# A change to a kernel

A Trainium2 kernel in raw Bass. Each change is traced through the code before it is run; then its result is given, and at the end why.

## The inputs

The reference program's inputs, by name, type and shape:

~~~text
x: float32 [4096, 512]
adj: int32 [4096, 4096]
L0_gnn_Wq: float32 [512, 512]
L0_gnn_bq: float32 [512]
L0_gnn_Wk: float32 [512, 512]
L0_gnn_bk: float32 [512]
L0_gnn_Wv: float32 [512, 512]
L0_gnn_bv: float32 [512]
L0_gnn_Wo: float32 [512, 512]
L0_gnn_bo: float32 [512]
L0_gnn_W1: float32 [2048, 512]
L0_gnn_b1: float32 [2048]
L0_gnn_W2: float32 [512, 2048]
L0_gnn_b2: float32 [512]
L0_gnn_ln1_g: float32 [512]
L0_gnn_ln1_b: float32 [512]
L0_gnn_ln2_g: float32 [512]
L0_gnn_ln2_b: float32 [512]
~~~

## The kernel

This version passes the check below. Parts that the changes do not touch are left out, as marked.

~~~python
import numpy as np
import concourse.bass as bass
from concourse import mybir
from contextlib import ExitStack
F32 = mybir.dt.float32
I32 = mybir.dt.int32
U32 = mybir.dt.uint32
ALU = mybir.AluOpType
ACT = mybir.ActivationFunctionType
AX = mybir.AxisListType
P = 128
N = 4096
D = 512
H = 8
DK = D // H
F = 2048
EPS = 1e-5
SCALE = DK ** -0.5
CD = D // P
CF = F // P
T = N // P
G = 512
NG = N // G
TG = G // P
CK = 4
KEYS = CK * P
MASKED = -8e9
RESET = 1e30
ITEMS = T * (N // KEYS)
TAB_KV, TAB_ADJ, TAB_REL, TAB_ROW, TAB_KEEP, TAB_RST, TAB = 0, 4, 8, 12, 13, 14, 16
def project_qkv(nc, xT, wT, b_q, b_k, b_v, q_tab, kv_tab):
    with ExitStack() as ctx:
        sb = lambda name, shape, dt=F32: ctx.enter_context(nc.sbuf_tensor(f"qkv_{name}", shape, dt))
        sem = lambda name: ctx.enter_context(nc.semaphore(f"qkv_{name}"))
        w = [sb(f"w_{n}", [P, CD, D]) for n in "qkv"]
        bq = sb("bq", [P, CD])
# ... lines 37 to 39 left out
        kv = [sb(f"kv_{b}", [P, TG, 2, D]) for b in range(2)]
        q_ps = ctx.enter_context(nc.psum_tensor("qkv_q_ps", [P, 4, G], F32))
        kv_ps = ctx.enter_context(nc.psum_tensor("qkv_kv_ps", [P, 4, D], F32))
        w_in = sem("w_in")
        x_in = [sem(f"x_in_{b}") for b in range(2)]
        q_out = [sem(f"q_out_{b}") for b in range(2)]
        kv_out = [sem(f"kv_out_{b}") for b in range(2)]
        q_sum, q_done = sem("q_sum"), sem("q_done")
        kv_sum, kv_done = sem("kv_sum"), sem("kv_done")
        block = ctx.enter_context(nc.Block())
        @block.sync
        def _(sp):
            for n in range(3):
                sp.dma_start(w[n][:, :, :], wT[n].rearrange("(c p) o -> p c o", p=P)).then_inc(w_in, 16)
            sp.dma_start(bq[:, :], b_q).then_inc(w_in, 16)
            for n, b in enumerate((b_k, b_v)):
                sp.dma_start(bkv[:, n, :], b.rearrange("(a o) -> a o", a=1).broadcast_to([P, D])).then_inc(w_in, 16)
            def load(g, b):
                sp.dma_start(x[b][:, :, :], xT[:, bass.ds(g * G, G)].rearrange("(c p) n -> p c n", p=P)).then_inc(x_in[b], 16)
            def store(g, b):
                sp.wait_ge(q_done, (g + 1) * CD)
                sp.dma_start(q_tab[bass.ds(g * G, G), :].rearrange("(t p) f -> p t f", p=P),
                             q[b][:, :, :, :].rearrange("p t c q -> p t (c q)")).then_inc(q_out[b], 16)
                sp.wait_ge(kv_done, (g + 1) * 2 * TG)
                sp.dma_start(kv_tab[bass.ds(g * G, G), :].rearrange("(t p) f -> p t f", p=P),
                             kv[b][:, :, :, :].rearrange("p t c q -> p t (c q)")).then_inc(kv_out[b], 16)
            load(0, 0)
            load(1, 1)
            with sp.Fori(0, NG // 2 - 1) as pair:
                g2 = pair * 2
                for b in range(2):
                    store(g2 + b, b)
                    load(g2 + b + 2, b)
            for b in range(2):
                store(NG - 2 + b, b)
            for b in range(2):
                sp.wait_ge(q_out[b], 16 * NG // 2)
                sp.wait_ge(kv_out[b], 16 * NG // 2)
        @block.tensor
        def _(pe):
            pe.wait_ge(w_in, 16 * 6)
            def group(g, b, half):
                pe.wait_ge(x_in[b], half)
                for c in range(CD):
                    if not (isinstance(g, int) and g == 0):
                        pe.wait_ge(q_done, g * CD + c - 3)
                    for i in range(CD):
                        mm = pe.matmul(q_ps[:, c, :], w[0][:, i, c * P:(c + 1) * P], x[b][:, i, :],
                                       start=i == 0, stop=i == CD - 1)
                    mm.then_inc(q_sum, 1)
                for t in range(TG):
                    for n in range(2):
                        at = 2 * t + n
                        if at >= 4 or not (isinstance(g, int) and g == 0):
                            pe.wait_ge(kv_done, g * 2 * TG + at - 3)
                        for i in range(CD):
                            mm = pe.matmul(kv_ps[:, at % 4, :], x[b][:, i, t * P:(t + 1) * P], w[1 + n][:, i, :],
                                           start=i == 0, stop=i == CD - 1)
                        mm.then_inc(kv_sum, 1)
            for b in range(2):
                group(b, b, 16)
            with pe.Fori(1, NG // 2) as pair:
                g2 = pair * 2
                for b in range(2):
                    group(g2 + b, b, g2 * 8 + 16)
        @block.scalar
        def _(act):
            act.wait_ge(w_in, 16 * 6)
            def group(g, b, stored):
                if stored is not None:
                    act.wait_ge(q_out[b], stored)
                for c in range(CD):
                    act.wait_ge(q_sum, g * CD + c + 1)
                    act.activation(q[b][:, :, c, :], q_ps[:, c, :].rearrange("p (t q) -> p t q", q=P),
                                   ACT.Identity, bias=bq[:, c:c + 1]).then_inc(q_done, 1)
            for b in range(2):
                group(b, b, None)
            with act.Fori(1, NG // 2) as pair:
                g2 = pair * 2
                for b in range(2):
                    group(g2 + b, b, g2 * 8)
        @block.vector
        def _(dve):
            dve.wait_ge(w_in, 16 * 6)
            def group(g, b, stored):
                if stored is not None:
                    dve.wait_ge(kv_out[b], stored)
                for at in range(2 * TG):
                    dve.wait_ge(kv_sum, g * 2 * TG + at + 1)
                    dve.tensor_tensor(kv[b][:, at // 2, at % 2, :], kv_ps[:, at % 4, :], bkv[:, at % 2, :],
                                      ALU.add).then_inc(kv_done, 1)
            for b in range(2):
                group(b, b, None)
            with dve.Fori(1, NG // 2) as pair:
                g2 = pair * 2
                for b in range(2):
                    group(g2 + b, b, g2 * 8)
def attend(nc, tab, adj_tab, q_tab, kv_tab, ctx_out, ident_in, iota_in, items):
    with ExitStack() as ctx:
        sb = lambda name, shape, dt=F32: ctx.enter_context(nc.sbuf_tensor(f"att_{name}", shape, dt))
        two = lambda name, shape, dt=F32: [sb(f"{name}_{b}", shape, dt) for b in range(2)]
        ps = lambda name, shape: ctx.enter_context(nc.psum_tensor(f"att_{name}", shape, F32))
        sem = lambda name: ctx.enter_context(nc.semaphore(f"att_{name}"))
        ident = sb("ident", [P, P])
        iota = sb("iota", [P, P])
        item = two("item", [P, TAB], I32)
        kv = two("kv", [P, CK, 2 * D])
        adj = two("adj", [P, CK, P], I32)
        qT = two("qT", [P, CD, P])
        maskT = two("maskT", [P, CK, P])
        mask = two("mask", [P, KEYS])
        kT = two("kT", [P, CD, KEYS])
        s = two("s", [P, H, KEYS])
        NPT = 3
        pT = sb("pT", [P, NPT, CK, P])
        gmax = two("gmax", [P, H])
        mold = sb("mold", [P, H])
        mrun = sb("mrun", [P, H])
# ... lines 158 to 164 left out
        cout = two("cout", [P, D])
        tr_ps = ps("tr_ps", [P, 2, KEYS])
        s_ps = ps("s_ps", [P, 2, KEYS])
        pT_ps = ps("pT_ps", [P, 2, KEYS])
        o_ps = ps("o_ps", [P, 2, D])
        const_in = sem("const_in")
        item_in = [sem(f"item_in_{b}") for b in range(2)]
        kv_in = [sem(f"kv_in_{b}") for b in range(2)]
        adj_in = [sem(f"adj_in_{b}") for b in range(2)]
        q_in = [sem(f"q_in_{b}") for b in range(2)]
        ctx_stored = sem("ctx_stored")
        maskT_done = sem("maskT_done")
        tr_done = sem("tr_done")
        tr_read = sem("tr_read")
        s_done = sem("s_done")
        s_read = sem("s_read")
        stat_done = sem("stat_done")
# ... lines 182 to 185 left out
        pv_done = sem("pv_done")
        o_done = sem("o_done")
        c_done = sem("c_done")
        init = sem("init")
        chain = sem("chain")
        block = ctx.enter_context(nc.Block())
        def known(i, least):
            return isinstance(i, int) and i < least
        def uses(i, b):
            return 16 * (i // 2 + 1) if isinstance(i, int) else (i - b) * 8 + 16
        @block.sync
        def _(sp):
            sp.dma_start(ident[:, :], ident_in).then_inc(const_in, 16)
            sp.dma_start(iota[:, :], iota_in).then_inc(const_in, 16)
            def load(i, b):
                if not known(i, 2):
                    sp.wait_ge(c_done, i - 1)
                    sp.wait_ge(ctx_stored, (i - 1) * 16)
                sp.dma_start(item[b][:, :], tab[bass.ds(i * P, P), :]).then_inc(item_in[b], 16)
            for b in range(2):
                load(b, b)
            with sp.Fori(0, items // 2) as pair:
                i2 = pair * 2
                for b in range(2):
                    load(i2 + b + 2, b)
        @block.gpsimd
        def _(pool):
            def gather(out, src, b, col):
                return pool.indirect_dma_start(out=out, out_offset=None, in_=src,
                                               in_offset=bass.IndirectOffsetOnAxis(ap=item[b][:, col:col + 1].bitcast(U32), axis=0))
            def load(i, b):
                pool.wait_ge(item_in[b], uses(i, b))
                if not known(i, 2):
                    pool.wait_ge(maskT_done, i - 1)
                for c in range(CK):
                    gather(adj[b][:, c, :], adj_tab, b, TAB_ADJ + c).then_inc(adj_in[b], 16)
                if not known(i, 2):
                    pool.wait_ge(s_done, (i - 1) * H)
                gather(qT[b][:, :, :].rearrange("p c q -> p (c q)"), q_tab, b, TAB_ROW).then_inc(q_in[b], 16)
                if not known(i, 2):
                    pool.wait_ge(pv_done, (i - 1) * H)
                for c in range(CK):
                    gather(kv[b][:, c, :], kv_tab, b, TAB_KV + c).then_inc(kv_in[b], 16)
            def store(i, b):
                pool.wait_ge(c_done, i + 1)
                pool.indirect_dma_start(out=ctx_out, out_offset=bass.IndirectOffsetOnAxis(ap=item[b][:, TAB_ROW:TAB_ROW + 1].bitcast(U32), axis=0),
                                        in_=cout[b][:, :], in_offset=None).then_inc(ctx_stored, 16)
                pool.wait_ge(ctx_stored, (i + 1) * 16)
            for b in range(2):
                load(b, b)
            with pool.Fori(0, items // 2) as pair:
                i2 = pair * 2
                for b in range(2):
                    store(i2 + b, b)
                    load(i2 + b + 2, b)
        @block.tensor
        def _(pe):
            pe.wait_ge(const_in, 32)
            def tr(a, b, n):
                at = a * 5 + n
                if n == 0:
                    pe.wait_ge(maskT_done, a + 1)
                if n == 1:
                    pe.wait_ge(kv_in[b], CK * uses(a, b))
                if not (isinstance(at, int) and at < 2):
                    pe.wait_ge(tr_read, at - 1)
                bank = (b + n) % 2
                for c in range(CK):
                    src = maskT[b][:, c, :] if n == 0 else kv[b][:, c, (n - 1) * P:n * P]
                    mm = pe.transpose(tr_ps[:, bank, c * P:(c + 1) * P], src, ident[:, :])
                mm.then_inc(tr_done, 1)
            def scores(a, b, h):
                if h == 0:
                    pe.wait_ge(q_in[b], uses(a, b))
                if h % 2 == 0:
                    pe.wait_ge(tr_read, a * 5 + h // 2 + 2)
                at = a * H + h
                if not (isinstance(at, int) and at < 2):
                    pe.wait_ge(s_read, at - 1)
                r = (h % 2) * DK
                pe.matmul(s_ps[:, h % 2, :], qT[b][r:r + DK, h // 2, :], kT[b][r:r + DK, h // 2, :],
                          start=True, stop=True).then_inc(s_done, 1)
            def probT(i, b, h):
                at = i * H + h
                pe.wait_ge(p_done, at + 1)
                if not (isinstance(at, int) and at < 2):
                    pe.wait_ge(pT_read, at - 1)
                for c in range(CK):
                    mm = pe.transpose(pT_ps[:, h % 2, c * P:(c + 1) * P], s[b][:, h, c * P:(c + 1) * P], ident[:, :])
                mm.then_inc(pT_done, 1)
            def values(i, b, h, slot):
                pe.wait_ge(pT_read, i * H + h + 1)
                if h == 0 and not known(i, 2):
                    pe.wait_ge(o_done, i - 1)
                for c in range(CK):
                    mm = pe.matmul(o_ps[:, b, h * DK:(h + 1) * DK], pT[:, slot, c, :],
                                   kv[b][:, c, D + h * DK:D + (h + 1) * DK], start=c == 0, stop=c == CK - 1)
                mm.then_inc(pv_done, 1)
            def step(i, b):
                for n in range(H + 2):
                    if n < 5:
                        tr(i + 1, 1 - b, n)
                    if n < H:
                        probT(i, b, n)
                    if 1 <= n <= H:
                        values(i, b, n - 1, (n - 1) % 2)
                    if n >= 2:
                        scores(i + 1, 1 - b, n - 2)
# ... lines 294 to 304 left out
        def _(act):
            def tr(a, b, n):
                act.wait_ge(tr_done, a * 5 + n + 1)
                if n == 0 and not known(a, 2):
                    act.wait_ge(s_read, (a - 1) * H)
                if n == 1 and not known(a, 2):
                    act.wait_ge(s_done, (a - 1) * H)
                out = mask[b][:, :] if n == 0 else kT[b][:, n - 1, :]
                act.activation(out, tr_ps[:, (b + n) % 2, :], ACT.Copy).then_inc(tr_read, 1)
            def alphas(a, b, half):
                hs = slice(4 * half, 4 * half + 4)
                act.wait_ge(stat_done, 2 * a + half + 1)
                if half == 0 and not known(a, 2):
                    act.wait_ge(o_done, a - 1)
                act.activation(alpha[b][:, hs], mdiff[b][:, hs], ACT.Exp, scale=SCALE).then_inc(alpha_done, 1)
            def probs(a, b, h):
                if h % 4 == 0:
                    alphas(a, b, h // 4)
                act.activation(s[b][:, h, :], s[b][:, h, :], ACT.Exp, bias=negm[b][:, h:h + 1], scale=SCALE,
                               accum_out=gsum[b][:, h:h + 1]).then_inc(p_done, 1)
            def probT(i, b, h, slot):
                at = i * H + h
                act.wait_ge(pT_done, at + 1)
                if not (isinstance(at, int) and at < 2):
                    act.wait_ge(pv_done, at - 1)
                act.activation(pT[:, slot, :, :].rearrange("p c q -> p (c q)"), pT_ps[:, h % 2, :], ACT.Copy)\
                   .then_inc(pT_read, 1)
            def step(i, b):
                for n in range(H + 2):
                    if n < 4:
                        probs(i, b, 4 + n)
                    if n < 5:
                        tr(i + 1, 1 - b, n)
                    if n < H:
                        probT(i, b, n, n % 2)
                    if n >= 6:
                        probs(i + 1, 1 - b, n - 6)
            for n in range(5):
                tr(0, 0, n)
            for h in range(4):
                probs(0, 0, h)
            for b in range(2):
                step(b, b)
            with act.Fori(1, items // 2) as pair:
                i2 = pair * 2
                for b in range(2):
                    step(i2 + b, b)
        @block.vector
        def _(dve):
            dve.memset(mrun[:, :], 0.0).then_inc(init, 1)
            dve.memset(lrun[:, :], 0.0).then_inc(init, 1)
            dve.memset(orun[:, :, :], 0.0).then_inc(init, 1)
            dve.wait_ge(init, 3)
            dve.wait_ge(const_in, 32)
            STAT, MASKS, MERGE = 4, 5, 6
            LINKS = 2 * STAT + MASKS + MERGE
            def link(ins, at):
                ins.then_inc(chain, 1)
                dve.wait_ge(chain, at)
            def masks(a, b, at):
                dve.wait_ge(adj_in[b], CK * uses(a, b))
                if not known(a, 2):
                    dve.wait_ge(tr_done, (a - 2) * 5 + 1)
                for c in range(CK):
                    dve.scalar_tensor_tensor(maskT[b][:, c, :], iota[:, :], item[b][:, TAB_REL + c:TAB_REL + c + 1].bitcast(F32),
                                             adj[b][:, c, :], op0=ALU.is_equal, op1=ALU.add).then_inc(chain, 1)
                dve.wait_ge(chain, at + CK)
                dve.tensor_scalar(maskT[b][:, :, :], maskT[b][:, :, :], 0.0, MASKED, op0=ALU.is_equal, op1=ALU.mult)\
                   .then_inc(maskT_done, 1)
                dve.wait_ge(maskT_done, a + 1)
            def scores(a, b, h):
                if h == 0:
                    dve.wait_ge(tr_read, a * 5 + 1)
                    if not known(a, 2):
                        dve.wait_ge(pT_done, (a - 1) * H)
                dve.wait_ge(s_done, a * H + h + 1)
                dve.tensor_tensor_reduce(out=s[b][:, h, :], in0=s_ps[:, h % 2, :], in1=mask[b][:, :], scale=1.0,
                                         scalar=-3e38, op0=ALU.add, op1=ALU.max,
                                         accum_out=gmax[b][:, h:h + 1]).then_inc(s_read, 1)
            def stats(a, b, half, at):
                hs = slice(4 * half, 4 * half + 4)
                dve.wait_ge(s_read, a * H + 4 * half + 4)
                if half == 0 and not known(a, 2):
                    dve.wait_ge(p_done, (a - 1) * H)
                link(dve.tensor_scalar(mold[:, hs], mrun[:, hs], item[b][:, TAB_KEEP:TAB_KEEP + 1].bitcast(F32),
                                       item[b][:, TAB_RST:TAB_RST + 1].bitcast(F32), op0=ALU.mult, op1=ALU.add), at + 1)
                link(dve.tensor_tensor(mrun[:, hs], mold[:, hs], gmax[b][:, hs], ALU.max), at + 2)
                link(dve.tensor_tensor(mdiff[b][:, hs], mold[:, hs], mrun[:, hs], ALU.subtract), at + 3)
                link(dve.tensor_scalar(negm[b][:, hs], mrun[:, hs], -SCALE, None, op0=ALU.mult), at + 4)
                dve.sem_inc(stat_done, 1)
            def merge(i, b, at):
                dve.wait_ge(p_done, i * H + H)
                dve.wait_ge(alpha_done, 2 * i + 2)
                link(dve.tensor_tensor(lrun[:, :], lrun[:, :], alpha[b][:, :], ALU.mult), at + 1)
                link(dve.tensor_tensor(lrun[:, :], lrun[:, :], gsum[b][:, :], ALU.add), at + 2)
                link(dve.reciprocal(rinv[:, :], lrun[:, :]), at + 3)
                link(dve.tensor_tensor(orun[:, :, :], orun[:, :, :], alpha[b][:, :].unsqueeze(2).broadcast_to([P, H, DK]),
                                       ALU.mult), at + 4)
                dve.wait_ge(pv_done, i * H + H)
                dve.tensor_tensor(orun[:, :, :], orun[:, :, :], o_ps[:, b, :].rearrange("p (h d) -> p h d", d=DK),
                                  ALU.add).then_inc(o_done, 1)
                dve.wait_ge(o_done, i + 1)
                if not known(i, 2):
                    dve.wait_ge(ctx_stored, (i - 1) * 16)
                dve.tensor_tensor(cout[b][:, :].rearrange("p (h d) -> p h d", d=DK), orun[:, :, :],
                                  rinv[:, :].unsqueeze(2).broadcast_to([P, H, DK]), ALU.mult).then_inc(c_done, 1)
                dve.wait_ge(c_done, i + 1)
            PER = 2 * STAT + CK + 4
            FIRST = 2 * CK + 2 * STAT
            def step(i, b):
                at = i * PER + FIRST
                for n in range(2, H + 2):
                    scores(i + 1, 1 - b, n - 2)
                    if n == 5:
                        stats(i + 1, 1 - b, 0, at)
                stats(i + 1, 1 - b, 1, at + STAT)
                merge(i, b, at + 2 * STAT)
                masks(i + 2, b, at + 2 * STAT + 4)
            dve.wait_ge(item_in[0], 16)
            masks(0, 0, 0)
            masks(1, 1, CK)
            for h in range(H):
                scores(0, 0, h)
            stats(0, 0, 0, 2 * CK)
            stats(0, 0, 1, 2 * CK + STAT)
# ... lines 430 to 435 left out
def feed_forward(nc, x_rows, ctx_rows, woT, w1T, w2T, b_o, b_1, b_2, g_1, be_1, g_2, be_2, ident_in, out):
    with ExitStack() as ctx:
        sb = lambda name, shape, dt=F32: ctx.enter_context(nc.sbuf_tensor(f"ff_{name}", shape, dt))
        sem = lambda name: ctx.enter_context(nc.semaphore(f"ff_{name}"))
        ident = sb("ident", [P, P])
# ... lines 441 to 460 left out
        tr_ps = ctx.enter_context(nc.psum_tensor("ff_tr_ps", [P, 2, G], F32))
        row_ps = ctx.enter_context(nc.psum_tensor("ff_row_ps", [P, 4, D], F32))
        hid_ps = ctx.enter_context(nc.psum_tensor("ff_hid_ps", [P, 2, G], F32))
        w_in = sem("w_in")
        cx_in = [sem(f"cx_in_{b}") for b in range(2)]
        x_in = sem("x_in")
        tr_done, tr_read = sem("tr_done"), sem("tr_read")
        row_done, row_read = sem("row_done"), sem("row_read")
        hid_done, hid_read = sem("hid_done"), sem("hid_read")
        h1_done, ob_done = sem("h1_done"), sem("ob_done")
        var_done, root_done = sem("var_done"), sem("root_done")
        chain = sem("chain")
# ... lines 473 to 475 left out
        first = lambda g: isinstance(g, int) and g == 0
        @block.sync
        def _(sp):
            sp.dma_start(ident[:, :], ident_in).then_inc(w_in, 16)
            sp.dma_start(wo[:, :, :], woT.rearrange("(c p) o -> p c o", p=P)).then_inc(w_in, 16)
            for n, v in enumerate((b_o, g_1, be_1, b_2, g_2, be_2)):
                sp.dma_start(vec[:, n, :], v.rearrange("(a o) -> a o", a=1).broadcast_to([P, D])).then_inc(w_in, 16)
            sp.dma_start(b1[:, :], b_1).then_inc(w_in, 16)
            rows = lambda ap, g: ap[bass.ds(g * G, G), :].rearrange("(t p) f -> p t f", p=P)
            def load(g, b):
                if not (isinstance(g, int) and g < 2):
                    sp.wait_ge(tr_done, (g - 2) * 2 * CD + CD)
                sp.dma_start(cx[b][:, :, :], rows(ctx_rows, g)).then_inc(cx_in[b], 16)
            def load_x(g):
                if not first(g):
                    sp.wait_ge(h1_done, g * TG)
                sp.dma_start(xr[:, :, :], rows(x_rows, g)).then_inc(x_in, 16)
            def store(g):
                sp.wait_ge(ob_done, (g + 1) * TG)
                sp.dma_start(rows(out, g), ob[:, :, :]).then_inc(stored, 16)
            load(0, 0)
            load_x(0)
            sp.dma_start(w1[:, :, :], w1T.rearrange("(c p) o -> p c o", p=P)).then_inc(w_in, 16)
            sp.dma_start(w2[:, :, :], w2T.rearrange("(c p) o -> p c o", p=P)).then_inc(w_in, 16)
            load(1, 1)
            with sp.Fori(0, NG // 2 - 1) as pair:
                g2 = pair * 2
                for b in range(2):
                    load_x(g2 + b + 1)
                    load(g2 + b + 2, b)
                    store(g2 + b)
            load_x(NG - 1)
            store(NG - 2)
            store(NG - 1)
            sp.wait_ge(stored, 16 * NG)
        ROWS = 2 * TG
        def row_at(g, kind, t):
            if kind == 0:
                return t if first(g) else TG + (g - 1) * ROWS + t
            last = isinstance(g, int) and g == NG - 1
            return TG + g * ROWS + (0 if last else TG) + t
        @block.tensor
        def _(pe):
            pe.wait_ge(w_in, 16 * 11)
            def tr(at, src, c):
                if not (isinstance(at, int) and at < 2):
                    pe.wait_ge(tr_read, at - 1)
                for t in range(TG):
                    mm = pe.transpose(tr_ps[:, c % 2, t * P:(t + 1) * P], src[:, t, c * P:(c + 1) * P], ident[:, :])
                mm.then_inc(tr_done, 1)
            def attn_rows(g, b):
                pe.wait_ge(cx_in[b], 16 * (g // 2 + 1) if isinstance(g, int) else (g - b) * 8 + 16)
                for c in range(CD):
                    tr(g * 2 * CD + c, cx[b], c)
                pe.wait_ge(tr_read, g * 2 * CD + CD)
                for t in range(TG):
                    if not (first(g) and t < 2):
                        pe.wait_ge(row_read, row_at(g, 0, t) - 1)
                    for i in range(CD):
                        mm = pe.matmul(row_ps[:, t % 2, :], cxT[:, i, t * P:(t + 1) * P], wo[:, i, :],
                                       start=i == 0, stop=i == CD - 1)
                    mm.then_inc(row_done, 1)
            def hidden(g, b):
                for t in range(TG):
                    pe.wait_ge(h1_done, g * TG + t + 1)
                for c in range(CD):
                    tr(g * 2 * CD + CD + c, h1[b], c)
                pe.wait_ge(tr_read, (g + 1) * 2 * CD)
                for f in range(CF):
                    pe.wait_ge(hid_read, g * CF + f + 1)
                    for i in range(CD):
                        mm = pe.matmul(hid_ps[:, f % 2, :], w1[:, i, f * P:(f + 1) * P], h1T[:, i, :],
                                       start=i == 0, stop=i == CD - 1)
                    mm.then_inc(hid_done, 1)
            def out_rows(g):
                pe.wait_ge(hid_read, (g + 1) * CF + 2)
                for t in range(TG):
                    pe.wait_ge(row_read, row_at(g, 1, t) - 1)
                    for i in range(CF):
                        mm = pe.matmul(row_ps[:, 2 + t % 2, :], hid[:, i, t * P:(t + 1) * P], w2[:, i, :],
                                       start=i == 0, stop=i == CF - 1)
                    mm.then_inc(row_done, 1)
            attn_rows(0, 0)
            with pe.Fori(0, NG // 2 - 1) as pair:
                g2 = pair * 2
                for b in range(2):
                    hidden(g2 + b, b)
                    attn_rows(g2 + b + 1, 1 - b)
                    out_rows(g2 + b)
            hidden(NG - 2, 0)
            attn_rows(NG - 1, 1)
            out_rows(NG - 2)
            hidden(NG - 1, 1)
            out_rows(NG - 1)
        @block.scalar
        def _(act):
            act.wait_ge(w_in, 16 * 11)
            act.wait_ge(eps_set, 1)
            act.sem_inc(hid_read, 2)
            def tr(g, kind, out):
                for c in range(CD):
                    act.wait_ge(tr_done, g * 2 * CD + kind * CD + c + 1)
                    act.activation(out[:, c, :], tr_ps[:, c % 2, :], ACT.Copy).then_inc(tr_read, 1)
            def root(g, kind, t):
                mean_var, rstd = ((mv, rs), (mv2, rs2))[kind]
                act.wait_ge(var_done, row_at(g, kind, t) + 1)
                act.activation(rstd[:, t, :], mean_var[:, t, 1:2], ACT.Sqrt, bias=eps[:, :]).then_inc(root_done, 1)
            def attn_rows(g):
                if isinstance(g, int) and g == 1:
                    act.wait_ge(row_done, TG)
                elif not first(g):
                    act.wait_ge(row_done, TG + (g - 2) * ROWS + TG)
                tr(g, 0, cxT)
                for t in range(TG):
                    root(g, 0, t)
            def out_rows(g):
                for t in range(TG - 1):
                    root(g, 1, t)
            def hidden(g):
                if not first(g):
                    act.wait_ge(hid_done, g * CF)
                tr(g, 1, h1T)
                if not first(g):
                    root(g - 1, 1, TG - 1)
                    act.wait_ge(row_done, TG + g * ROWS)
                for f in range(CF):
                    act.wait_ge(hid_done, g * CF + f + 1)
                    act.activation(hid[:, f, :], hid_ps[:, f % 2, :], ACT.Relu, bias=b1[:, f:f + 1]).then_inc(hid_read, 1)
            attn_rows(0)
            hidden(0)
            attn_rows(1)
            out_rows(0)
            with act.Fori(1, NG - 1) as g:
                hidden(g)
                attn_rows(g + 1)
                out_rows(g)
            hidden(NG - 1)
            out_rows(NG - 1)
            root(NG - 1, 1, TG - 1)
        @block.vector
        def _(dve):
            dve.wait_ge(w_in, 16 * 11)
            dve.memset(eps[:, :], EPS).then_inc(eps_set, 1)
            def norm(at, rows, out, stat, mean_var, rstd, gain, shift, sem_done, root_at):
                def link(ins):
                    nonlocal at
                    at = at + 1
                    ins.then_inc(chain, 1)
                    dve.wait_ge(chain, at)
                link(dve.bn_stats(stat, rows))
                dve.bn_aggr(mean_var, stat).then_inc(var_done, 1)
                dve.wait_ge(root_done, root_at)
                link(dve.reciprocal(rstd, rstd))
                link(dve.tensor_scalar(rows, rows, mean_var[:, 0:1], rstd, op0=ALU.subtract, op1=ALU.mult))
                link(dve.tensor_tensor(rows, rows, vec[:, gain, :], ALU.mult))
                dve.tensor_tensor(out, rows, vec[:, shift, :], ALU.add).then_inc(sem_done, 1)
            CH1 = 6
            def chain_at(g, kind, t):
                base = row_at(g, kind, t)
                return base * CH1
            def attn_rows(g, b):
                dve.wait_ge(x_in, (g + 1) * 16)
                for t in range(TG):
                    at = chain_at(g, 0, t)
                    dve.tensor_tensor(xr[:, t, :], xr[:, t, :], vec[:, BO, :], ALU.add).then_inc(chain, 1)
                    dve.wait_ge(chain, at + 1)
                    dve.wait_ge(row_done, row_at(g, 0, t) + 1)
                    dve.tensor_tensor(xr[:, t, :], xr[:, t, :], row_ps[:, t % 2, :], ALU.add).then_inc(row_read, 1)
                    dve.wait_ge(row_read, row_at(g, 0, t) + 1)
                    if t == 0 and not (isinstance(g, int) and g < 2):
                        dve.wait_ge(tr_done, (g - 1) * 2 * CD)
                    norm(at + 1, xr[:, t, :], h1[b][:, t, :], bn[:, t, :], mv[:, t, :], rs[:, t, :], G1, BE1, h1_done, row_at(g, 0, t) + 1)
                    dve.wait_ge(h1_done, g * TG + t + 1)
                    dve.sem_inc(chain, 1)
            def out_rows(g, b):
                for t in range(TG):
                    at = chain_at(g, 1, t)
                    dve.tensor_tensor(h1[b][:, t, :], h1[b][:, t, :], vec[:, B2, :], ALU.add).then_inc(chain, 1)
                    dve.wait_ge(chain, at + 1)
                    dve.wait_ge(row_done, row_at(g, 1, t) + 1)
                    dve.tensor_tensor(h1[b][:, t, :], h1[b][:, t, :], row_ps[:, 2 + t % 2, :], ALU.add).then_inc(row_read, 1)
                    dve.wait_ge(row_read, row_at(g, 1, t) + 1)
                    if t == 0 and not first(g):
                        dve.wait_ge(stored, g * 16)
                    norm(at + 1, h1[b][:, t, :], ob[:, t, :], bn2[:, t, :], mv2[:, t, :], rs2[:, t, :], G2, BE2, ob_done, row_at(g, 1, t) + 1)
                    dve.sem_inc(chain, 1)
            attn_rows(0, 0)
            with dve.Fori(0, NG // 2 - 1) as pair:
                g2 = pair * 2
                for b in range(2):
                    attn_rows(g2 + b + 1, 1 - b)
                    out_rows(g2 + b, b)
            attn_rows(NG - 1, 1)
            out_rows(NG - 2, 0)
            out_rows(NG - 1, 1)
def layer(nc, a):
    q_tab = nc.dram_tensor("q_tab", [N, D], F32, kind="Internal").ap()
    kv_tab = nc.dram_tensor("kv_tab", [N, 2 * D], F32, kind="Internal").ap()
    ctx_rows = nc.dram_tensor("ctx_rows", [N, D], F32, kind="Internal").ap()
    project_qkv(nc, a["xT"], [a["wqT"], a["wkT"], a["wvT"]], a["bq"], a["bk"], a["bv"], q_tab, kv_tab)
    attend(nc, a["tab"], a["adj_tab"], q_tab, kv_tab, ctx_rows, a["ident"], a["iota"], ITEMS)
    feed_forward(nc, a["x"], ctx_rows, a["woT"], a["w1T"], a["w2T"], a["bo"], a["b1"], a["b2"], a["g1"], a["be1"],
                 a["g2"], a["be2"], a["ident"], a["out"])
def item_table():
    tab = np.zeros((ITEMS + 2, P, TAB), np.int32)
    real = tab.view(np.float32)
    p = np.arange(P)
    for i in range(ITEMS + 2):
        t, g = (i // (N // KEYS), i % (N // KEYS)) if i < ITEMS else (0, 0)
        for c in range(CK):
            col = g * KEYS + c * P + p
            tab[i, :, TAB_KV + c] = col
            tab[i, :, TAB_ADJ + c] = t * N + col
            real[i, :, TAB_REL + c] = col - t * P
        tab[i, :, TAB_ROW] = t * P + p
        real[i, :, TAB_KEEP] = float(g > 0)
        real[i, :, TAB_RST] = 0.0 if g else -RESET
    return tab.reshape(-1, TAB)
def kernel(**inputs):
    import concourse.bacc as bacc
    from concourse.bass_utils import run_bass_kernel_spmd
# ... lines 697 to 708 left out
    arrays["iota"] = np.tile(np.arange(P, dtype=np.float32), (P, 1))
    arrays["tab"] = item_table()
    nc = bacc.Bacc("TRN2", target_bir_lowering=False, num_devices=1)
    args = {k: nc.dram_tensor(f"in_{k}", v.shape, _mybir.dt.from_np(v.dtype), kind="ExternalInput").ap()
            for k, v in arrays.items()}
    args["out"] = nc.dram_tensor("out_rows", [N, D], F32, kind="ExternalOutput").ap()
# ... lines 715 to 718 left out
~~~

## The check

Each version is built for the chip and then run in the instruction-level simulator with its race detector on. The run must end, and the outputs must be finite and agree with the reference within bounds. A version can fail by a data race, a semaphore race, a deadlock, NaN or inf, wrong values, a read of memory that it has not written, or a refusal by the build. The simulator fills memory that was never written with NaN and refuses most reads of bytes that still belong to an earlier tile. The race detector takes semaphore waits and drains, with what follows from them, as order. Queue order serves between TensorE's matmuls and transposes, except in the row-tile case below; on another engine it does not order a compute instruction's write after an earlier compute instruction's read, whatever the distance. It also counts as data races, when nothing orders them, two engines on one PSUM bank and 32-partition quadrant, reads included; two matmuls from different row tiles of one tiling mode into one bank and quadrant; and two Pool instructions in which different Q7 cores both read or both write the same 16 partitions, the cores being counted from each operand's start partition. A wait on an engine's compute instruction covers its earlier compute instructions. Most reads of SBUF or PSUM bytes last written under another tensor's name are refused, padding included.

## Change 1, to the kernel above

~~~diff
--- before.py
+++ after.py
@@ -27,7 +27,11 @@
 MASKED = -8e9
 RESET = 1e30
 ITEMS = T * (N // KEYS)
-TAB_KV, TAB_ADJ, TAB_REL, TAB_ROW, TAB_KEEP, TAB_RST, TAB = 0, 4, 8, 12, 13, 14, 16
+TAB_K, TAB_ADJ, TAB_REL, TAB_Q, TAB_V, TAB_KEEP, TAB_RST, TAB_OUT, TAB = 0, 4, 8, 12, 13, 17, 18, 19, 21
+AHEAD = 3
+def wait_alone(engine, semaphore, value, met):
+    engine.wait_ge(semaphore, value)
+    engine.wait_ge(*met)
 def project_qkv(nc, xT, wT, b_q, b_k, b_v, q_tab, kv_tab):
     with ExitStack() as ctx:
         sb = lambda name, shape, dt=F32: ctx.enter_context(nc.sbuf_tensor(f"qkv_{name}", shape, dt))
@@ -57,12 +61,13 @@
             def load(g, b):
                 sp.dma_start(x[b][:, :, :], xT[:, bass.ds(g * G, G)].rearrange("(c p) n -> p c n", p=P)).then_inc(x_in[b], 16)
             def store(g, b):
-                sp.wait_ge(q_done, (g + 1) * CD)
+                wait_alone(sp, q_done, (g + 1) * CD, (w_in, 16))
                 sp.dma_start(q_tab[bass.ds(g * G, G), :].rearrange("(t p) f -> p t f", p=P),
                              q[b][:, :, :, :].rearrange("p t c q -> p t (c q)")).then_inc(q_out[b], 16)
-                sp.wait_ge(kv_done, (g + 1) * 2 * TG)
-                sp.dma_start(kv_tab[bass.ds(g * G, G), :].rearrange("(t p) f -> p t f", p=P),
-                             kv[b][:, :, :, :].rearrange("p t c q -> p t (c q)")).then_inc(kv_out[b], 16)
+                wait_alone(sp, kv_done, (g + 1) * 2 * TG, (w_in, 16))
+                for n in range(2):
+                    sp.dma_start(kv_tab[n][bass.ds(g * G, G), :].rearrange("(t p) f -> p t f", p=P),
+                                 kv[b][:, :, n, :]).then_inc(kv_out[b], 16)
             load(0, 0)
             load(1, 1)
             with sp.Fori(0, NG // 2 - 1) as pair:
@@ -74,7 +79,7 @@
                 store(NG - 2 + b, b)
             for b in range(2):
                 sp.wait_ge(q_out[b], 16 * NG // 2)
-                sp.wait_ge(kv_out[b], 16 * NG // 2)
+                sp.wait_ge(kv_out[b], 16 * NG)
         @block.tensor
         def _(pe):
             pe.wait_ge(w_in, 16 * 6)
@@ -133,8 +138,8 @@
             with dve.Fori(1, NG // 2) as pair:
                 g2 = pair * 2
                 for b in range(2):
-                    group(g2 + b, b, g2 * 8)
-def attend(nc, tab, adj_tab, q_tab, kv_tab, ctx_out, ident_in, iota_in, items):
+                    group(g2 + b, b, g2 * 16)
+def attend(nc, tab, adj_tab, q_tab, k_tab, v_tab, ctx_out, ident_in, iota_in, items):
     with ExitStack() as ctx:
         sb = lambda name, shape, dt=F32: ctx.enter_context(nc.sbuf_tensor(f"att_{name}", shape, dt))
         two = lambda name, shape, dt=F32: [sb(f"{name}_{b}", shape, dt) for b in range(2)]
@@ -142,8 +147,11 @@
         sem = lambda name: ctx.enter_context(nc.semaphore(f"att_{name}"))
         ident = sb("ident", [P, P])
         iota = sb("iota", [P, P])
-        item = two("item", [P, TAB], I32)
-        kv = two("kv", [P, CK, 2 * D])
+        tab_a = two("tab_a", [P, TAB_V], I32)
+        tab_b = two("tab_b", [P, TAB_OUT - TAB_V], I32)
+        tab_c = two("tab_c", [P, 2], I32)
+        k = two("k", [P, CK, D])
+        v = two("v", [P, CK, D])
         adj = two("adj", [P, CK, P], I32)
         qT = two("qT", [P, CD, P])
         maskT = two("maskT", [P, CK, P])
@@ -168,8 +176,11 @@
         pT_ps = ps("pT_ps", [P, 2, KEYS])
         o_ps = ps("o_ps", [P, 2, D])
         const_in = sem("const_in")
-        item_in = [sem(f"item_in_{b}") for b in range(2)]
-        kv_in = [sem(f"kv_in_{b}") for b in range(2)]
+        tab_a_in = [sem(f"tab_a_in_{b}") for b in range(2)]
+        tab_b_in = [sem(f"tab_b_in_{b}") for b in range(2)]
+        tab_c_in = [sem(f"tab_c_in_{b}") for b in range(2)]
+        k_in = [sem(f"k_in_{b}") for b in range(2)]
+        v_in = [sem(f"v_in_{b}") for b in range(2)]
         adj_in = [sem(f"adj_in_{b}") for b in range(2)]
         q_in = [sem(f"q_in_{b}") for b in range(2)]
         ctx_stored = sem("ctx_stored")
@@ -197,47 +208,85 @@
         def _(sp):
             sp.dma_start(ident[:, :], ident_in).then_inc(const_in, 16)
             sp.dma_start(iota[:, :], iota_in).then_inc(const_in, 16)
-            def load(i, b):
+            def load(i, b, part, first, last, landed):
+                sp.dma_start(part[b][:, :], tab[bass.ds(i * P, P), first:last]).then_inc(landed[b], 16)
+            def load_a(i, b):
                 if not known(i, 2):
-                    sp.wait_ge(c_done, i - 1)
-                    sp.wait_ge(ctx_stored, (i - 1) * 16)
-                sp.dma_start(item[b][:, :], tab[bass.ds(i * P, P), :]).then_inc(item_in[b], 16)
-            for b in range(2):
-                load(b, b)
-            with sp.Fori(0, items // 2) as pair:
-                i2 = pair * 2
-                for b in range(2):
-                    load(i2 + b + 2, b)
+                    sp.wait_ge(k_in[b], CK * uses(i - 2, b))
+                    sp.wait_ge(adj_in[b], CK * uses(i - 2, b))
+                    sp.wait_ge(q_in[b], uses(i - 2, b))
+                    wait_alone(sp, maskT_done, i - 1, (const_in, 32))
+                load(i, b, tab_a, TAB_K, TAB_V, tab_a_in)
+            def load_b(i, b):
+                if not known(i, 2):
+                    sp.wait_ge(v_in[b], CK * uses(i - 2, b))
+                    wait_alone(sp, stat_done, 2 * i - 2, (const_in, 32))
+                load(i, b, tab_b, TAB_V, TAB_OUT, tab_b_in)
+            def load_c(i, b):
+                if not known(i, 2):
+                    wait_alone(sp, ctx_stored, (i - 1) * 16, (const_in, 32))
+                load(i, b, tab_c, TAB_OUT, TAB, tab_c_in)
+            def step(i, b):
+                load_a(i + 3, 1 - b)
+                load_b(i + 2, b)
+                load_c(i + 1, 1 - b)
+            for b in range(2):
+                load_a(b, b)
+                load_b(b, b)
+            load_a(2, 0)
+            load_c(0, 0)
+            for b in range(2):
+                step(b, b)
+            with sp.Fori(1, items // 2) as pair:
+                for b in range(2):
+                    step(pair * 2 + b, b)
         @block.gpsimd
         def _(pool):
-            def gather(out, src, b, col):
+            pool.wait_ge(const_in, 32)
+            def gather(out, src, index):
                 return pool.indirect_dma_start(out=out, out_offset=None, in_=src,
-                                               in_offset=bass.IndirectOffsetOnAxis(ap=item[b][:, col:col + 1].bitcast(U32), axis=0))
-            def load(i, b):
-                pool.wait_ge(item_in[b], uses(i, b))
+                                               in_offset=bass.IndirectOffsetOnAxis(ap=index.bitcast(U32), axis=0))
+            def load_kq(i, b):
+                pool.wait_ge(tab_a_in[b], uses(i, b))
                 if not known(i, 2):
+                    pool.wait_ge(tr_done, (i - 1) * 5)
                     pool.wait_ge(maskT_done, i - 1)
+                    pool.wait_ge(s_done, (i - 1) * H)
+                pool.wait_ge(const_in, 32)
                 for c in range(CK):
-                    gather(adj[b][:, c, :], adj_tab, b, TAB_ADJ + c).then_inc(adj_in[b], 16)
-                if not known(i, 2):
-                    pool.wait_ge(s_done, (i - 1) * H)
-                gather(qT[b][:, :, :].rearrange("p c q -> p (c q)"), q_tab, b, TAB_ROW).then_inc(q_in[b], 16)
+                    gather(adj[b][:, c, :], adj_tab, tab_a[b][:, TAB_ADJ + c:TAB_ADJ + c + 1]).then_inc(adj_in[b], 16)
+                for c in range(CK):
+                    gather(k[b][:, c, :], k_tab, tab_a[b][:, TAB_K + c:TAB_K + c + 1]).then_inc(k_in[b], 16)
+                gather(qT[b][:, :, :].rearrange("p c q -> p (c q)"), q_tab, tab_a[b][:, TAB_Q:TAB_Q + 1])\
+                    .then_inc(q_in[b], 16)
+            def load_v(i, b):
+                pool.wait_ge(tab_b_in[b], uses(i, b))
                 if not known(i, 2):
                     pool.wait_ge(pv_done, (i - 1) * H)
+                pool.wait_ge(const_in, 32)
                 for c in range(CK):
-                    gather(kv[b][:, c, :], kv_tab, b, TAB_KV + c).then_inc(kv_in[b], 16)
+                    gather(v[b][:, c, :], v_tab, tab_b[b][:, c:c + 1]).then_inc(v_in[b], 16)
             def store(i, b):
-                pool.wait_ge(c_done, i + 1)
-                pool.indirect_dma_start(out=ctx_out, out_offset=bass.IndirectOffsetOnAxis(ap=item[b][:, TAB_ROW:TAB_ROW + 1].bitcast(U32), axis=0),
+                pool.wait_ge(tab_c_in[b], uses(i, b))
+                pool.wait_ge(ctx_stored, i * 16)
+                wait_alone(pool, c_done, i + 1, (const_in, 32))
+                pool.indirect_dma_start(out=ctx_out, out_offset=bass.IndirectOffsetOnAxis(ap=tab_c[b][:, 0:1].bitcast(U32), axis=0),
                                         in_=cout[b][:, :], in_offset=None).then_inc(ctx_stored, 16)
-                pool.wait_ge(ctx_stored, (i + 1) * 16)
-            for b in range(2):
-                load(b, b)
-            with pool.Fori(0, items // 2) as pair:
-                i2 = pair * 2
-                for b in range(2):
-                    store(i2 + b, b)
-                    load(i2 + b + 2, b)
+            def step(i, b):
+                load_kq(i + 2, b)
+                load_v(i + 1, 1 - b)
+                if not known(i, 1):
+                    store(i - 1, 1 - b)
+            for b in range(2):
+                load_kq(b, b)
+            load_v(0, 0)
+            for b in range(2):
+                step(b, b)
+            with pool.Fori(1, items // 2) as pair:
+                for b in range(2):
+                    step(pair * 2 + b, b)
+            store(items - 1, 1)
+            pool.wait_ge(ctx_stored, items * 16)
         @block.tensor
         def _(pe):
             pe.wait_ge(const_in, 32)
@@ -246,12 +295,12 @@
                 if n == 0:
                     pe.wait_ge(maskT_done, a + 1)
                 if n == 1:
-                    pe.wait_ge(kv_in[b], CK * uses(a, b))
+                    pe.wait_ge(k_in[b], CK * uses(a, b))
                 if not (isinstance(at, int) and at < 2):
                     pe.wait_ge(tr_read, at - 1)
                 bank = (b + n) % 2
                 for c in range(CK):
-                    src = maskT[b][:, c, :] if n == 0 else kv[b][:, c, (n - 1) * P:n * P]
+                    src = maskT[b][:, c, :] if n == 0 else k[b][:, c, (n - 1) * P:n * P]
                     mm = pe.transpose(tr_ps[:, bank, c * P:(c + 1) * P], src, ident[:, :])
                 mm.then_inc(tr_done, 1)
             def scores(a, b, h):
@@ -275,11 +324,13 @@
                 mm.then_inc(pT_done, 1)
             def values(i, b, h, slot):
                 pe.wait_ge(pT_read, i * H + h + 1)
+                if h == 0:
+                    pe.wait_ge(v_in[b], CK * uses(i, b))
                 if h == 0 and not known(i, 2):
                     pe.wait_ge(o_done, i - 1)
                 for c in range(CK):
                     mm = pe.matmul(o_ps[:, b, h * DK:(h + 1) * DK], pT[:, slot, c, :],
-                                   kv[b][:, c, D + h * DK:D + (h + 1) * DK], start=c == 0, stop=c == CK - 1)
+                                   v[b][:, c, h * DK:(h + 1) * DK], start=c == 0, stop=c == CK - 1)
                 mm.then_inc(pv_done, 1)
             def step(i, b):
                 for n in range(H + 2):
@@ -362,11 +413,12 @@
                 ins.then_inc(chain, 1)
                 dve.wait_ge(chain, at)
             def masks(a, b, at):
+                dve.wait_ge(tab_a_in[b], uses(a, b))
                 dve.wait_ge(adj_in[b], CK * uses(a, b))
                 if not known(a, 2):
                     dve.wait_ge(tr_done, (a - 2) * 5 + 1)
                 for c in range(CK):
-                    dve.scalar_tensor_tensor(maskT[b][:, c, :], iota[:, :], item[b][:, TAB_REL + c:TAB_REL + c + 1].bitcast(F32),
+                    dve.scalar_tensor_tensor(maskT[b][:, c, :], iota[:, :], tab_a[b][:, TAB_REL + c:TAB_REL + c + 1].bitcast(F32),
                                              adj[b][:, c, :], op0=ALU.is_equal, op1=ALU.add).then_inc(chain, 1)
                 dve.wait_ge(chain, at + CK)
                 dve.tensor_scalar(maskT[b][:, :, :], maskT[b][:, :, :], 0.0, MASKED, op0=ALU.is_equal, op1=ALU.mult)\
@@ -377,17 +429,19 @@
                     dve.wait_ge(tr_read, a * 5 + 1)
                     if not known(a, 2):
                         dve.wait_ge(pT_done, (a - 1) * H)
-                dve.wait_ge(s_done, a * H + h + 1)
+                wait_alone(dve, s_done, a * H + h + 1, (const_in, 32))
                 dve.tensor_tensor_reduce(out=s[b][:, h, :], in0=s_ps[:, h % 2, :], in1=mask[b][:, :], scale=1.0,
                                          scalar=-3e38, op0=ALU.add, op1=ALU.max,
                                          accum_out=gmax[b][:, h:h + 1]).then_inc(s_read, 1)
             def stats(a, b, half, at):
                 hs = slice(4 * half, 4 * half + 4)
                 dve.wait_ge(s_read, a * H + 4 * half + 4)
+                if half == 0:
+                    dve.wait_ge(tab_b_in[b], uses(a, b))
                 if half == 0 and not known(a, 2):
                     dve.wait_ge(p_done, (a - 1) * H)
-                link(dve.tensor_scalar(mold[:, hs], mrun[:, hs], item[b][:, TAB_KEEP:TAB_KEEP + 1].bitcast(F32),
-                                       item[b][:, TAB_RST:TAB_RST + 1].bitcast(F32), op0=ALU.mult, op1=ALU.add), at + 1)
+                link(dve.tensor_scalar(mold[:, hs], mrun[:, hs], tab_b[b][:, TAB_KEEP - TAB_V:TAB_KEEP - TAB_V + 1].bitcast(F32),
+                                       tab_b[b][:, TAB_RST - TAB_V:TAB_RST - TAB_V + 1].bitcast(F32), op0=ALU.mult, op1=ALU.add), at + 1)
                 link(dve.tensor_tensor(mrun[:, hs], mold[:, hs], gmax[b][:, hs], ALU.max), at + 2)
                 link(dve.tensor_tensor(mdiff[b][:, hs], mold[:, hs], mrun[:, hs], ALU.subtract), at + 3)
                 link(dve.tensor_scalar(negm[b][:, hs], mrun[:, hs], -SCALE, None, op0=ALU.mult), at + 4)
@@ -420,7 +474,6 @@
                 stats(i + 1, 1 - b, 1, at + STAT)
                 merge(i, b, at + 2 * STAT)
                 masks(i + 2, b, at + 2 * STAT + 4)
-            dve.wait_ge(item_in[0], 16)
             masks(0, 0, 0)
             masks(1, 1, CK)
             for h in range(H):
@@ -484,14 +537,14 @@
             rows = lambda ap, g: ap[bass.ds(g * G, G), :].rearrange("(t p) f -> p t f", p=P)
             def load(g, b):
                 if not (isinstance(g, int) and g < 2):
-                    sp.wait_ge(tr_done, (g - 2) * 2 * CD + CD)
+                    wait_alone(sp, tr_done, (g - 2) * 2 * CD + CD, (w_in, 16))
                 sp.dma_start(cx[b][:, :, :], rows(ctx_rows, g)).then_inc(cx_in[b], 16)
             def load_x(g):
                 if not first(g):
-                    sp.wait_ge(h1_done, g * TG)
+                    wait_alone(sp, h1_done, g * TG, (w_in, 16))
                 sp.dma_start(xr[:, :, :], rows(x_rows, g)).then_inc(x_in, 16)
             def store(g):
-                sp.wait_ge(ob_done, (g + 1) * TG)
+                wait_alone(sp, ob_done, (g + 1) * TG, (w_in, 16))
                 sp.dma_start(rows(out, g), ob[:, :, :]).then_inc(stored, 16)
             load(0, 0)
             load_x(0)
@@ -623,6 +676,7 @@
                     ins.then_inc(chain, 1)
                     dve.wait_ge(chain, at)
                 link(dve.bn_stats(stat, rows))
+                dve.wait_ge(w_in, 16)
                 dve.bn_aggr(mean_var, stat).then_inc(var_done, 1)
                 dve.wait_ge(root_done, root_at)
                 link(dve.reciprocal(rstd, rstd))
@@ -670,24 +724,25 @@
             out_rows(NG - 1, 1)
 def layer(nc, a):
     q_tab = nc.dram_tensor("q_tab", [N, D], F32, kind="Internal").ap()
-    kv_tab = nc.dram_tensor("kv_tab", [N, 2 * D], F32, kind="Internal").ap()
+    k_tab = nc.dram_tensor("k_tab", [N, D], F32, kind="Internal").ap()
+    v_tab = nc.dram_tensor("v_tab", [N, D], F32, kind="Internal").ap()
     ctx_rows = nc.dram_tensor("ctx_rows", [N, D], F32, kind="Internal").ap()
-    project_qkv(nc, a["xT"], [a["wqT"], a["wkT"], a["wvT"]], a["bq"], a["bk"], a["bv"], q_tab, kv_tab)
-    attend(nc, a["tab"], a["adj_tab"], q_tab, kv_tab, ctx_rows, a["ident"], a["iota"], ITEMS)
+    project_qkv(nc, a["xT"], [a["wqT"], a["wkT"], a["wvT"]], a["bq"], a["bk"], a["bv"], q_tab, [k_tab, v_tab])
+    attend(nc, a["tab"], a["adj_tab"], q_tab, k_tab, v_tab, ctx_rows, a["ident"], a["iota"], ITEMS)
     feed_forward(nc, a["x"], ctx_rows, a["woT"], a["w1T"], a["w2T"], a["bo"], a["b1"], a["b2"], a["g1"], a["be1"],
                  a["g2"], a["be2"], a["ident"], a["out"])
 def item_table():
-    tab = np.zeros((ITEMS + 2, P, TAB), np.int32)
+    tab = np.zeros((ITEMS + AHEAD, P, TAB), np.int32)
     real = tab.view(np.float32)
     p = np.arange(P)
-    for i in range(ITEMS + 2):
+    for i in range(ITEMS + AHEAD):
         t, g = (i // (N // KEYS), i % (N // KEYS)) if i < ITEMS else (0, 0)
         for c in range(CK):
             col = g * KEYS + c * P + p
-            tab[i, :, TAB_KV + c] = col
+            tab[i, :, TAB_K + c] = tab[i, :, TAB_V + c] = col
             tab[i, :, TAB_ADJ + c] = t * N + col
             real[i, :, TAB_REL + c] = col - t * P
-        tab[i, :, TAB_ROW] = t * P + p
+        tab[i, :, TAB_Q] = tab[i, :, TAB_OUT] = t * P + p
         real[i, :, TAB_KEEP] = float(g > 0)
         real[i, :, TAB_RST] = 0.0 if g else -RESET
     return tab.reshape(-1, TAB)
~~~

### Trace

1. Diff inventory.
- Table: columns become K 0-3, ADJ 4-7, REL 8-11, Q 12, V 13-16, KEEP 17, RST 18, OUT 19, width 21. `AHEAD = 3`. `wait_alone` adds a second wait.
- `project_qkv`: the kv store splits into two DMAs, and the `kv_out` thresholds double.
- `attend` buffers: `item` becomes `tab_a` [P,13], `tab_b` [P,6], `tab_c` [P,2]. `kv` becomes `k` and `v`. Semaphores split likewise.
- `attend` SP and Pool streams are rewritten. PE waits on `k_in` and `v_in`. DVE waits on `tab_a_in` and `tab_b_in`, and loses `dve.wait_ge(item_in[0], 16)`.
- `feed_forward`: second waits on `w_in`, one inside `norm`.
- `layer` and `item_table`: two DRAM tables and ITEMS+3 items.
- Part of `kernel` and of `project_qkv` is left out; those lines are not used here.

2. Columns and bounds. `tab_b` holds columns 13..18: V at 0-3, KEEP at 17-13=4, RST at 18-13=5, which are the slices used. `tab_c` column 0 is OUT. With items = 32*8 = 256, the furthest loads are `load_a(258)`, `load_b(257)` and `load_c(256)`. The table has items 0..258, so all are inside. Padding items carry valid indices because t, g = 0, 0.

3. `kv_out` counts. Each group now adds 32. Group g2+b needs g2/2 earlier stores of its parity: 32*g2/2 = `g2 * 16`. For g=2 that is 32, and for g=6 it is 96. The final wait `16 * NG` = 128 = 4 groups * 32. Each threshold is the full sum of what has been issued, and the next store of that parity needs `kv_done` from the DVE work behind the wait. `kv[b][:, :, n, :]` is [P,4,512] and matches the destination. SP ends only once both tables have landed.

4. Can `(w_in, 16)` be met by different increments? Six DMAs add to it in the first kernel. SP reaches that wait only after `q_done` or `kv_done`, whose producers follow `wait_ge(w_in, 16 * 6)`, so all 96 counts already precede it. In `feed_forward`, SP has issued w1 and w2 before its first `wait_alone`, and `tr_done`, `h1_done` and `ob_done` come from engines past 16*11. In `norm`, DVE itself waited for 176. The extra wait has no free choice left. `const_in` is always awaited at its total, 32.

5. `tab_a` reuse. Readers are the nine gathers of `load_kq` and the DVE masks. `load_a(2,0)` waits `k_in[0]` 4*16=64, `adj_in[0]` 64, `q_in[0]` 16 and `maskT_done` 1. A DMA semaphore at its full increment means landed data, per the Trainium skill's DMA page, so the offset reads are over. Middle trip, pair=5, b=0: `load_a(13,1)` uses item 11, (11-1)*8+16=96, which is the sixth odd item. Correct. Could later gathers add to these counts while SP waits? `load_kq(13)` first needs the `tab_a_in` count of this very load, so they cannot.

6. `tab_b` reuse. `load_b(i)` waits for v gathers of item i-2 and `stat_done` 2i-2, which covers both halves of items 0..i-2. `sem_inc(stat_done)` follows `link`, which waits on `chain`, so the reads of KEEP and RST are complete. Half 1 needs no new `tab_b_in` wait because half 0 took it on the same engine.

7. `tab_c`, `cout` and the context rows. `load_c(i)` waits `ctx_stored` (i-1)*16, so store i-2 has read its offsets. Stores overwrite the same rows for eight items; are they ordered? The old trailing wait is gone, but `pool.wait_ge(ctx_stored, i * 16)` precedes store i, leaving only one store in flight. That also makes intermediate thresholds unambiguous for SP and DVE. `merge(i)` still waits (i-1)*16 before it writes `cout[b]`. Pool ends on 256*16.

8. Gather destinations. For item i: `adj` waits `maskT_done` i-1; `k` waits `tr_done` (i-1)*5, all five transposes of item i-2; `qT` waits `s_done` (i-1)*8; `v` waits `pv_done` (i-1)*8. At i=2 these are 1, 5, 8 and 8. Reads: PE takes `k_in` at n=1 and `v_in` at h=0 before the first value matmul. `v[b]` columns h*64 reach 512 at most. Each consumer passes its wait before producing the count that releases the next gather, so no threshold can be shared.

9. The removed `item_in` wait. `masks` now waits `tab_a_in[b]` directly, and `stats` waits `tab_b_in[b]`. Every read of the new names has a DMA writer behind a wait.

10. Is there a cycle? First trips: Pool's `load_kq(2)` needs `tab_a` item 2, issued by SP in its prologue, plus PE scores of item 0. DVE `step(0)` needs values of item 0, whose `load_v(0)` is in Pool's prologue. It then runs `masks(2)`, fed by Pool step 0. SP step 1 waits `maskT_done` 3, from DVE step 0; its `load_c(2)` waits 16 from `store(0)` in Pool step 1. That store needs tab_a(3) and tab_b(2) from SP step 0, and tab_c(0) from the prologue. In general, Pool step i needs SP step i-1 or older, and SP step i's last load needs Pool step i's store. DVE merge(i) needs store(i-2) from Pool step i-1, whose gathers need only PE step i-1 or older. The dependencies run backwards in time.

11. Last trip. `load_a(258)` waits gathers of item 256, issued in Pool step 254, and `maskT_done` 257; DVE reaches 258. `load_b(257)` waits `stat_done` 512, and DVE reaches 514. `load_c(256)` waits `ctx_stored` 255*16, supplied by `store(254)` in Pool step 255. No wait is left unmet.

12. What remains in flight at block end? The last `tab_a`, `tab_b` and `tab_c` loads on SP have no printed waiter, and `feed_forward` may reuse those bytes. The starting kernel likewise leaves the `kv` gather of item 257 with no printed waiter, but that one is on the Pool queue. Whether the Block exit orders SP's outstanding DMAs is not shown, and the Trainium skill does not say. This remains an open risk of a data race, not an established fault.

13. Neighbours and space. `k` plus `v` take 32 KiB, as `kv` did, and tables grow by tens of bytes. No PSUM bank assignment changes, and no compute operand changes partition start. `norm` gains no `chain` increment, so its six per row stand.

14. Weighing. No certain fault was found. The riskiest new access is the overwrite of `tab_a` under gathers that read it as offsets, closed by `sp.wait_ge(k_in[b], CK * uses(i - 2, b))` and its companions. The residue is the three unawaited SP loads at block end. A pass is expected.

Verdict before the run: it passes the check (chance of passing: 77 in 100).

### Result

The version failed with a data race.

~~~text
RaceCondition: Single-core race (core 0)
WRITE(ff_wo) without proper synchronization with prior op WRITE(att_tab_a_0) that updates att_tab_a_in_0 to 2080, but this WRITE only waited on att_tab_a_in_0 >= 2064. Both are SDMA packets (numbered per (queue, engine) ring, over the whole run, in the order their producers registered them): prior is packets on HWDGE queue of SP (qSPDynamicHW) engines 0,1,2,3,4,5,6,7,8,9,10,11,12,13,14,15 (#811 on engine 0); current is packets on HWDGE queue of SP (qSPDynamicHW) engines 0,1,2,3,4,5,6,7,8,9,10,11,12,13,14,15 (#815 on engine 0): same ring (engine 0), but no packet from #811 up to (not including) [cut]
Prior Instruction I-773 :  SP DMACopy out=[dt.int32@att_tab_a_0_set:[[13, 128], [1, 13]], R64[SP_bcreg0_lo:SP_bcreg0_hi]] in=[dt.int32@in_tab_set:R[SP_tmp_771][[21, 128], [1, 13]], R64[SP_bcreg0_lo:SP_bcreg0_hi]] queue=qSPDynamicHW mode=Copy oob_is_err=True cce_op=AluOpType.bypass single_packet=False ant_dge_precooked=True  update:S[att_tab_a_in_0]+=16
Current Instruction I-2657 :  SP DMACopy out=[dt.float32@ff_wo_set:[[2048, 128], [512, 4], [1, 512]]] in=[dt.float32@in_woT_set:[[512, 128], [65536, 4], [1, 512]]] queue=qSPDynamicHW mode=Copy oob_is_err=True cce_op=AluOpType.bypass single_packet=False ant_dge_precooked=True  update:S[ff_w_in]+=16
~~~

## Trying a fix

Step 12 found it: `load_a(258)` raises `att_tab_a_in_0` to 2080, the highest wait is 2064, and `ff_wo` overwrites its bytes. SP needs final waits for its three last loads. Pool's last `k_in[1]`, `q_in[1]` and `v_in[0]` gathers also lack printed waits.

~~~diff
--- before.py
+++ after.py
@@ -241,4 +241,7 @@
                 for b in range(2):
                     step(pair * 2 + b, b)
+            sp.wait_ge(tab_a_in[0], uses(items + 2, 0))
+            sp.wait_ge(tab_b_in[1], uses(items + 1, 1))
+            sp.wait_ge(tab_c_in[0], uses(items, 0))
         @block.gpsimd
         def _(pool):
@@ -288,4 +291,7 @@
             store(items - 1, 1)
             pool.wait_ge(ctx_stored, items * 16)
+            pool.wait_ge(k_in[1], CK * uses(items + 1, 1))
+            pool.wait_ge(q_in[1], uses(items + 1, 1))
+            pool.wait_ge(v_in[0], CK * uses(items, 0))
         @block.tensor
         def _(pe):
~~~

With `items` at 256, the SP waits are 2080, 2064 and 2064, and the Pool waits are 8256, 2064 and 8256. Each equals everything issued on its semaphore, so no count can be missed or met early, and all DMAs land before the block ends. A total set too high would deadlock, but the recount agrees with the message's 2080. The first run stopped at `ff_wo`, so a fault later in `feed_forward` could still be hidden; its changed lines only add waits already met. Chance of passing: 90 in 100.

The patched version passed the check.

The run shows that the six waits together leave no race, deadlock or later fault, and the three on SP are the ones that stand before the write of `ff_wo` in SP's own stream; the patched version was not run on a chip. The patch cures the fault and keeps the deeper prefetch, giving up only the overlap of the last padding transfers with the block's end. The three Pool waits were not tested alone, so their need is not proven; they may add more order than the check asks. No other printed place needs mending.

## Why change 1 failed

The rule that decides the case is that a write after an earlier write is not ordered, even on one queue of one DMA engine. The Trainium skill's DMA page says that only the full completion count shows that all the data landed. In the starting kernel SP loaded items only up to 257, and Pool's `pool.wait_ge(item_in[b], uses(i, b))` waited for each.

On a chip a late table write could overwrite 52 bytes per partition of `ff_wo`. By the page nothing excludes it, though the time between makes it improbable; not run.

The trace in hindsight. Step 12 reached the exact place: "The last `tab_a`, `tab_b` and `tab_c` loads on SP have no printed waiter". It then left the matter as an open risk because Block-exit ordering was not shown. That was the wrong turn. The DMA page gives the completion semaphore as the ordering that a kernel author has, and the step had already found that no one waited for these counts.

Step 12 also listed too little on Pool. The `k` and `qT` gathers of item 257 and the `v` gather of item 256 have no printed waiter either; the patched version waits for them. The starting kernel left `qT` and `kv` of item 257 unawaited and passed; what protected them is not visible in print. Step 14 ranked a missing wait as a residue and forecast a pass.

To carry over. When a change deepens prefetch, compare, per buffer, the count that the last DMA reaches with the highest count anyone waits for, before a later block reuses the bytes. Do not take the end of a block, or a shared queue, for completion of a load that SP issued.
